# A change to a kernel

A Trainium2 kernel in Tile for eight cores. Each change is traced through the code before it is run; then its result is given, and at the end why.

## The inputs

From the reference program:

~~~python
kernel_name = 'mk_prb_d1_jaxref_r4_74f626'
~~~

The reference program's inputs, by name, type and shape, before any split over the cores:

~~~text
L0_attn_x: bfloat16 [2, 2048, 256]
L0_attn_W_in: bfloat16 [768, 256]
L0_attn_W_out: bfloat16 [256, 256]
L0_ffn_ln_w: bfloat16 [256]
L0_ffn_ln_b: bfloat16 [256]
L0_ffn_router_w: bfloat16 [256, 8]
L0_ffn_gate_w: bfloat16 [8, 256, 512]
L0_ffn_up_w: bfloat16 [8, 256, 512]
L0_ffn_down_w: bfloat16 [8, 512, 256]
L0_ffn_sh_gate: bfloat16 [256, 512]
L0_ffn_sh_up: bfloat16 [256, 512]
L0_ffn_sh_down: bfloat16 [512, 256]
~~~

## The kernel

This version passes the check below.

~~~python
import numpy as np
import ml_dtypes
from concourse import mybir
import concourse.bass as bass
from concourse.libnrt import CoreAddress
from concourse.replica_groups import get_dma_mask_from_physical, logical_to_physical_core_id
BF = mybir.dt.bfloat16
FH = mybir.dt.float16
F32 = mybir.dt.float32
I32 = mybir.dt.int32
U32 = mybir.dt.uint32
AF = mybir.ActivationFunctionType
ALU = mybir.AluOpType
AX = mybir.AxisListType
NT = 4
NE = 8
BS = 64
NOV = 7
NSLOT = (NE + NOV) * BS
R2 = float(np.sqrt(2.0))
def input_shard_spec():
    return {"L0_attn_x": ("core_a", ("core_b", "hbm"), None)}
def _consts():
    j = np.arange(6, dtype=np.float32)
    alpha = (j + 1.0) ** (-1.5)
    tail = np.flip(np.cumsum(np.flip(alpha)))
    b = np.concatenate([np.zeros(1, np.float32), tail[1:].astype(np.float32), np.zeros(5, np.float32)])
    beta = (b / b.sum()).astype(np.float64)[1:6] * np.array([1, 1, 4, 1, 4.0])
    k = np.arange(128)
    ident = np.eye(128)
    strict = (k[:, None] < k[None, :]).astype(np.float64)
    mask = np.ones((128, 256))
    mask[:, :128] = (k[:, None] <= k[None, :])
    sel = np.zeros((128, 4, 65))
    sel[:, 0, [0, 32, 64]] = 1.0 / 256
    sel[:, 1, [0, 32, 64]] = -1.0
    sel[64, 2, 64] = -1.0
    sel[32, 3, 32] = -1.0
    cb = np.concatenate([ident, sel.reshape(128, 260), strict, mask], 1).astype(ml_dtypes.bfloat16)
    rev = np.tile(np.arange(8, 0, -1.0), (128, 1))
    a = np.tile(np.arange(8) * 64.0, (128, 1))
    jthr = np.tile((np.arange(7) + 1) * 64.0, (128, 1))
    jidx = np.tile(np.arange(7) * 1.0, (128, 1))
    one8 = np.ones((128, 8))
    bet = np.tile(np.repeat(beta, 2), (128, 1))
    pcol = k[:, None] + 128.0 * np.arange(8)[None, :]
    bcol = np.zeros((128, 1))
    bcol[:80, 0] = np.repeat(beta, 16)
    betb = np.tile(np.repeat(beta, 16), (128, 1))
    ch = (k[:, None] // 16 == np.arange(8)[None, :]).astype(np.float16)
    neg1 = -np.ones((128, 1))
    cf = np.concatenate([rev, a, jthr, jidx, one8, bet, pcol, bcol, neg1, betb], 1).astype(np.float32)
    msk = np.zeros((8, 128, 8), np.float32)
    for p in range(8):
        for r in range(8):
            if r // 4 == p // 4 and r < p:
                msk[p, :, r] = 1.0
    return cb, ch, cf, msk, beta
def kernel(tc, ins, outs):
    nc = tc.nc
    out = outs[0]
    V, S, G, T = nc.vector, nc.scalar, nc.gpsimd, nc.tensor
    cb_np, ch_np, cf_np, msk_np, beta = _consts()
    cb_d = nc.inline_tensor(cb_np, "cbf")
    ch_d = nc.inline_tensor(ch_np, "cfh")
    cf_d = nc.inline_tensor(cf_np, "cff")
    msk_d = nc.inline_tensor(msk_np, "cmsk")
    groups = [list(range(8))]
    with tc.sbuf_pool(name="sb", bufs=1) as sb, \
         tc.psum_pool(name="pst", bufs=2) as pst, \
         tc.psum_pool(name="psm", bufs=4) as psm, \
         tc.psum_pool(name="psf", bufs=1) as psf, \
         tc.tile_pool(name="dr", bufs=1, space=bass.MemoryType.DRAM) as dr:
        x = sb.tile([128, NT, 256], BF, name="x")
        xin = ins["L0_attn_x"][0].rearrange("(t p) d -> p t d", p=128)
        for h in range(2):
            nc.sync.dma_start(out=x[:, 2 * h:2 * h + 2], in_=xin[:, 2 * h:2 * h + 2])
        ca_ = sb.tile([128, 388], BF, name="ca_")
        nc.scalar.dma_start(out=ca_[:], in_=cb_d[:, 0:388])
        cb = sb.tile([128, 384], BF, name="cb")
        wio = sb.tile([128, 8, 256], BF, name="wio", tag="b4k")
        nc.sync.dma_start(out=wio[:, 0:6], in_=ins["L0_attn_W_in"].rearrange("(c p) d -> p c d", p=128))
        nc.sync.dma_start(out=cb[:], in_=cb_d[:, 388:772])
        rt = sb.tile([128, 2, NE], BF, name="rt")
        lw = sb.tile([128, 2], BF, name="lw")
        lb = sb.tile([128, 2], BF, name="lb")
        nc.sync.dma_start(out=rt[:], in_=ins["L0_ffn_router_w"].rearrange("(k p) e -> p k e", p=128))
        with nc.allow_non_contiguous_dma(reason="two tiny vectors"):
            nc.sync.dma_start(out=lw[:], in_=ins["L0_ffn_ln_w"].rearrange("(k p) -> p k", p=128))
            nc.sync.dma_start(out=lb[:], in_=ins["L0_ffn_ln_b"].rearrange("(k p) -> p k", p=128))
        wbc = sb.tile([128, 256], BF, name="wbc")
        bbc = sb.tile([128, 256], BF, name="bbc")
        nc.sync.dma_start(out=wbc[:], in_=ins["L0_ffn_ln_w"][:].partition_broadcast(128))
        nc.sync.dma_start(out=bbc[:], in_=ins["L0_ffn_ln_b"][:].partition_broadcast(128))
        cf = sb.tile([128, cf_np.shape[1]], F32, name="cf")
        nc.sync.dma_start(out=cf[:], in_=cf_d[:, :])
        ch = sb.tile([128, ch_np.shape[1]], FH, name="ch")
        nc.sync.dma_start(out=ch[:], in_=ch_d[:, :])
        shg = sb.tile([128, 2, 512], BF, name="shg")
        shu = sb.tile([128, 2, 512], BF, name="shu")
        shd = sb.tile([128, 4, 256], BF, name="shd")
        nc.sync.dma_start(out=shg[:], in_=ins["L0_ffn_sh_gate"].rearrange("(k p) f -> p k f", p=128))
        nc.sync.dma_start(out=shu[:], in_=ins["L0_ffn_sh_up"].rearrange("(k p) f -> p k f", p=128))
        nc.sync.dma_start(out=shd[:], in_=ins["L0_ffn_sh_down"].rearrange("(c p) d -> p c d", p=128))
        nc.sync.dma_start(out=wio[:, 6:8], in_=ins["L0_attn_W_out"].rearrange("(c p) d -> p c d", p=128))
        pid = nc.sync.partition_id()
        msk = sb.tile([128, 8], F32, name="msk")
        nc.sync.dma_start(out=msk[:], in_=msk_d[bass.ds(pid, 1)].rearrange("a p r -> (a p) r"))
        W = sb.tile([128, NE, 3072], BF, name="W")
        for e in range(NE):
            nc.sync.dma_start(out=W[:, e, 0:1024].rearrange("p (k f) -> p k f", k=2),
                              in_=ins["L0_ffn_gate_w"][e].rearrange("(k p) f -> p k f", p=128))
            nc.sync.dma_start(out=W[:, e, 1024:2048].rearrange("p (k f) -> p k f", k=2),
                              in_=ins["L0_ffn_up_w"][e].rearrange("(k p) f -> p k f", p=128))
            nc.sync.dma_start(out=W[:, e, 2048:3072].rearrange("p (c d) -> p c d", c=4),
                              in_=ins["L0_ffn_down_w"][e].rearrange("(c p) d -> p c d", p=128))
        ident = ca_[:, 0:128]
        strict = cb[:, 0:128]
        mask = cb[:, 128:384]
        ones = cb[:, 256:384]
        selb = ca_[:, 128:388].rearrange("p (a b) -> p a b", a=4)
        cor = sb.tile([128, 2, 65], FH, name="cor")
        G.tensor_copy(cor[:], selb[:, 2:4])
        identh = sb.tile([128, 128], FH, name="identh")
        identf = sb.tile([128, 128], F32, name="identf")
        iota_ = sb.tile([128, NSLOT], FH, name="iota")
        maskh_ = sb.tile([128, 256], FH, name="maskh")
        iota = iota_[:]
        maskh = maskh_[:]
        onesh = maskh_[:, 128:256]
        o = [0]
        def take(n):
            o[0] += n
            return cf[:, o[0] - n:o[0]]
        rev, cA, jthr, jidx, one8, bet10, pcol, bcol, neg1, betb = [take(n) for n in (8, 8, 7, 7, 8, 10, 8, 1, 1, 80)]
        warm = sb.tile([128, 1], F32, name="warm")
        G.memset(warm[:], 0.0)
        S.activation(warm[:], warm[:], AF.Silu)
        mhalf = sb.tile([128, 2, NT], F32, name="mhalf")
        G.memset(mhalf[:], -0.5)
        Sf = sb.tile([128, NT, 5, 16], F32, name="Sf")
        onesf = sb.tile([128, 1], F32, name="onesf")
        G.memset(onesf[:], 1.0)
        mine = sb.tile([128, 16], F32, name="mine")
        G.memset(mine[:], 0.0)
        F4 = dict(tag="f4", bufs=11)
        wz = sb.tile([128, 512], BF, name="wz", tag="tr")
        V.memset(wz[:], 0.0)
        pf = [psf.tile([128, 2, 256], F32, name=f"pf{i}") for i in range(2)]
        scr = [a[:].rearrange("p a b -> p (a b)") for a in pf]
        def dummy(n):
            for i in range(n):
                T.matmul(scr[1], lhsT=wz[:, 0:128], rhs=wz[:], start=True, stop=True)
        ms = tc.manual_schedule(engines={mybir.EngineType.PE, mybir.EngineType.Pool, mybir.EngineType.DVE, mybir.EngineType.Activation})
        ms.__enter__()
        dummy(6)
        st = sb.tile([128, NT, 6], F32, name="st")
        mv = sb.tile([128, NT, 2], F32, name="mv")
        for t in range(NT):
            V.bn_stats(st[:, t, :], x[:, t, :])
        for t in range(NT):
            V.bn_aggr(mv[:, t, :], st[:, t, :])
        mean = mv[:, :, 0]
        var = mv[:, :, 1]
        v2 = sb.tile([128, 2, NT], F32, name="v2")
        xT = sb.tile([128, 2, 512], BF, name="xT")
        ps = pst.tile([128, 2, 512], BF, name="tp")
        for k in range(2):
            for t in range(NT):
                T.transpose(ps[:, k, t * 128:(t + 1) * 128], x[:, t, k * 128:(k + 1) * 128], ident)
        V.tensor_scalar(v2[:, 0, :], var, 1e-5, None, op0=ALU.add)
        V.tensor_copy(xT[:, 0, :], ps[:, 0, :])
        V.scalar_tensor_tensor(v2[:, 1, :], v2[:, 0, :], 1e-5, var, op0=ALU.mult, op1=ALU.add)
        V.tensor_copy(xT[:, 1, :], ps[:, 1, :])
        rs = sb.tile([128, 2, NT], F32, name="rs")
        G.tensor_tensor(rs[:, 1], v2[:, 1], mhalf[:, 1], op=ALU.pow)
        G.tensor_tensor(rs[:, 0], v2[:, 0], mhalf[:, 0], op=ALU.pow)
        rs4 = sb.tile([128, NT], F32, name="rs4")
        G.tensor_scalar(rs4[:], rs[:, 0], 0.25, None, op0=ALU.mult)
        G.iota(iota, [[1, NSLOT]], base=0, channel_multiplier=0, allow_small_or_imprecise_dtypes=True)
        G.tensor_copy(identf[:], ident)
        G.tensor_copy(identh[:], ident)
        G.tensor_copy(maskh, mask)
        WT = sb.tile([128, 2, 1024], BF, name="WT")
        for k in range(2):
            ps = pst.tile([128, 768], BF, name="tp")
            for c in (2, 3, 4, 5, 0, 1):
                T.transpose(ps[:, c * 128:(c + 1) * 128], wio[:, c, k * 128:(k + 1) * 128], ident)
            if k == 0:
                S.copy(WT[:, k, 0:768], ps[:])
            else:
                V.tensor_copy(WT[:, k, 0:768], ps[:])
        mr = sb.tile([65, 512], FH, name="mr")
        mh = sb.tile([65, 512], FH, name="mh")
        sr = sb.tile([65, 768], FH, name="sr")
        sh_ = sb.tile([65, 768], FH, name="sh_")
        pm = scr[0][0:65, :]
        def rowsum(o_, i, rhs, last):
            for k in range(2):
                T.matmul(o_, lhsT=selb[:, i], rhs=rhs(k), start=(k == 0), stop=(last and k == 1))
        rowsum(pm, 0, lambda k: xT[:, k, :], True)
        pm2_ = psm.tile([128, 512], F32, name="mm")
        pm2 = pm2_[0:65, :]
        rowsum(pm2, 0, lambda k: xT[:, k, :], False)
        S.copy(mh[:], pm)
        HI, LO = 1.0 - 1e-6, -1.0 + 1e-6
        TK = [sb.tile([128, 1024], F32, name=f"TK{p}", **F4) for p in range(5)]
        vv = sb.tile([128, NT, 256], BF, name="vv")
        wr = sb.tile([128, 2, 2, NE], F32, name="wr")
        whl = sb.tile([128, 2, 2, 2, NE], BF, name="whl")
        V.tensor_tensor(wr[:, :, 0], rt[:], lw[:].unsqueeze(2).to_broadcast([128, 2, NE]), op=ALU.mult)
        V.tensor_tensor(wr[:, :, 1], rt[:], lb[:].unsqueeze(2).to_broadcast([128, 2, NE]), op=ALU.mult)
        nf = sb.tile([128, NT, 256], BF, name="nf", tag="nf")
        def z1(t):
            V.tensor_scalar(nf[:, t, :], x[:, t, :], mv[:, t, 0:1], rs[:, 1, t:t + 1], op0=ALU.subtract, op1=ALU.mult)
        V.tensor_copy(whl[:, :, 0], wr[:])
        z1(0)
        V.tensor_tensor(whl[:, :, 1], wr[:], whl[:, :, 0], op=ALU.subtract)
        for t in (1, 2, 3):
            z1(t)
        pkv = []
        def main(t):
            ps = psm.tile([128, 512], F32, name="mm")
            pkv.append(ps)
            for k in range(2):
                T.matmul(ps[:], lhsT=xT[:, k, t * 128:(t + 1) * 128], rhs=WT[:, k, 256:768], start=(k == 0), stop=False)
        def rank3(t):
            ps = pkv[t]
            T.matmul(ps[:], lhsT=mr[:, t * 128:(t + 1) * 128], rhs=sr[:, 256:768], start=False, stop=True)
            S.activation(TK[0][:, t * 256:(t + 1) * 256], ps[:, 0:256], AF.Copy, scale=rs4[:, t:t + 1])
            S.activation(vv[:, t, :], ps[:, 256:512], AF.Copy, scale=rs[:, 0, t:t + 1])
        pw_ = scr[1][0:65, :]
        rowsum(pw_, 1, lambda k: WT[:, k, 256:768], True)
        pr = psm.tile([128, 6, 2, NE], F32, name="mm")
        for t in range(NT):
            for k in range(2):
                T.matmul(pr[:, t], lhsT=xT[:, k, t * 128:(t + 1) * 128], rhs=whl[:, k, :, 0], start=(k == 0), stop=(k == 1))
        for k in range(2):
            T.matmul(pr[:, 4:6], lhsT=ones, rhs=whl[:, k], start=(k == 0), stop=(k == 1))
        S.copy(sh_[:, 256:768], pw_)
        T.matmul(pm2, lhsT=cor[0:65, 0], rhs=mh[:], start=False, stop=True)
        S.copy(mr[:], pm2)
        rowsum(pm, 1, lambda k: WT[:, k, 256:768], False)
        T.matmul(pm, lhsT=cor[0:65, 1], rhs=sh_[:, 256:768], start=False, stop=True)
        S.copy(sr[:, 256:768], pm)
        main(0)
        main(1)
        s1c0 = sb.tile([128, 2, NE], F32, name="s1c0")
        lg = sb.tile([128, NT, NE], F32, name="lg")
        B3 = [128, NT, NE]
        mx = sb.tile([128, NT], F32, name="mx")
        sc = sb.tile([128, NT], F32, name="sc")
        eq = sb.tile([128, NT, NE], F32, name="eq")
        m2 = sb.tile([128, NT], F32, name="m2")
        oh = sb.tile([128, NT, NE], BF, name="oh")
        def nmul(w_, op, a, b):
            V.tensor_tensor(nf[:, a:b], nf[:, a:b], w_[:].unsqueeze(1).to_broadcast([128, b - a, 256]), op=op)
        V.tensor_copy(s1c0[:], pr[:, 4])
        nmul(wbc, ALU.mult, 0, 1)
        V.tensor_tensor(s1c0[:], pr[:, 5], s1c0[:], op=ALU.add)
        nmul(bbc, ALU.add, 0, 1)
        V.tensor_tensor(lg[:], mean.unsqueeze(2).to_broadcast(B3), s1c0[:, 0:1, :].to_broadcast(B3), op=ALU.mult)
        nmul(wbc, ALU.mult, 1, 2)
        V.tensor_tensor(lg[:], pr[:, 0:4, 0, :], lg[:], op=ALU.subtract)
        nmul(bbc, ALU.add, 1, 2)
        V.tensor_tensor(lg[:], pr[:, 0:4, 1, :], lg[:], op=ALU.add)
        nmul(wbc, ALU.mult, 2, 3)
        V.tensor_tensor(lg[:], lg[:], rs[:, 1, :].unsqueeze(2).to_broadcast(B3), op=ALU.mult)
        nmul(bbc, ALU.add, 2, 3)
        V.tensor_tensor(lg[:], lg[:], s1c0[:, 1:2, :].to_broadcast(B3), op=ALU.add)
        nmul(wbc, ALU.mult, 3, 4)
        V.tensor_reduce(mx[:], lg[:], axis=AX.X, op=ALU.max)
        nmul(bbc, ALU.add, 3, 4)
        V.tensor_tensor(eq[:], lg[:], mx[:].unsqueeze(2).to_broadcast(B3), op=ALU.is_equal)
        ra = sb.tile([128, 2, NT], F32, name="ra")
        V.scalar_tensor_tensor(ra[:, 0], mean, -1.0, rs[:, 0], op0=ALU.mult, op1=ALU.mult)
        V.tensor_tensor(eq[:], eq[:], rev.unsqueeze(1).to_broadcast(B3), op=ALU.mult)
        V.tensor_scalar(ra[:, 1], rs[:, 0], 1.0, None, op0=ALU.add)
        V.tensor_reduce(m2[:], eq[:], axis=AX.X, op=ALU.max)
        V.tensor_tensor(oh[:], rev.unsqueeze(1).to_broadcast(B3), m2[:].unsqueeze(2).to_broadcast(B3), op=ALU.is_equal)
        nfT = sb.tile([128, 2, 512], BF, name="nfT")
        rank3(0)
        main(2)
        rank3(1)
        ps = pst.tile([128, 2, 512], BF, name="tp")
        for k in range(2):
            for t in range(NT):
                T.transpose(ps[:, k, t * 128:(t + 1) * 128], nf[:, t, k * 128:(k + 1) * 128], ident)
        V.tensor_copy(nfT[:].rearrange("p k s -> p (k s)"), ps[:].rearrange("p k s -> p (k s)"))
        rank3(2)
        S.activation(sc[:], mx[:], AF.Tanh, scale=0.5)
        V.tensor_scalar(sc[:], sc[:], 0.5, 0.5, op0=ALU.mult, op1=ALU.add)
        main(3)
        rank3(3)
        pk = pst.tile([128, NT + 1, NE], F32, name="tp")
        for t in range(NT):
            T.matmul(pk[:, NT, :], lhsT=ones, rhs=oh[:, t, :], start=(t == 0), stop=(t == NT - 1))
        for t in range(NT):
            for t2 in range(t):
                T.matmul(pk[:, t, :], lhsT=ones, rhs=oh[:, t2, :], start=(t2 == 0), stop=False)
            T.matmul(pk[:, t, :], lhsT=strict, rhs=oh[:, t, :], start=(t == 0), stop=True)
        B7 = [128, NE, NOV]
        B78 = [128, NOV, NE]
        g7 = sb.tile([128, NE, NOV], F32, name="g7")
        g8 = sb.tile([128, NOV, NE], F32, name="g8")
        ob = sb.tile([128, NE], F32, name="ob")
        cum = sb.tile([128, NE], F32, name="cum")
        bv = sb.tile([128, NE], F32, name="bv")
        ab = sb.tile([128, NE], F32, name="ab")
        sl = sb.tile([128, NT, NE], F32, name="sl")
        slf = sb.tile([128, NT], F32, name="slf")
        slh = sb.tile([128, NT], FH, name="slh")
        slb = sb.tile([128, 512], FH, name="slb")
        eb = sb.tile([128, NOV], F32, name="eb")
        ebi = sb.tile([128, NOV], I32, name="ebi")
        ebi2 = sb.tile([128, NOV], I32, name="ebi2")
        V.tensor_scalar(TK[0][:], TK[0][:], HI, LO, op0=ALU.min, op1=ALU.max)
        V.tensor_tensor(g7[:], pk[:, NT, :].unsqueeze(2).to_broadcast(B7), jthr.unsqueeze(1).to_broadcast(B7), op=ALU.is_gt)
        V.tensor_reduce(ob[:], g7[:], axis=AX.X, op=ALU.add)
        V.tensor_tensor_scan(cum[:], one8, ob[:], 0.0, op0=ALU.mult, op1=ALU.add)
        V.tensor_tensor(bv[:], cum[:], ob[:], op=ALU.subtract)
        V.tensor_tensor(g8[:], cum[:].unsqueeze(1).to_broadcast(B78), jidx.unsqueeze(2).to_broadcast(B78), op=ALU.is_le)
        V.tensor_scalar(bv[:], bv[:], 64.0, 448.0, op0=ALU.mult, op1=ALU.add)
        V.tensor_reduce(eb[:], g8[:], axis=AX.X, op=ALU.add)
        V.tensor_tensor(ab[:], cA, bv[:], op=ALU.subtract)
        V.tensor_scalar(ebi[:], eb[:], 7.0, None, op0=ALU.min)
        V.scalar_tensor_tensor(sl[:], pk[:, 0:NT, :], 64.0, ab[:].unsqueeze(1).to_broadcast(B3), op0=ALU.is_lt, op1=ALU.mult)
        V.tensor_tensor(sl[:], pk[:, 0:NT, :], sl[:], op=ALU.add)
        sq = [sb.tile([128, 1024], F32, name=n_, **F4) for n_ in ("sqk", "w4k", "ddk")]
        hs = sb.tile([128, 4, 512], BF, name="hs", **F4)
        sg4 = []
        def shared(c):
            pg = psm.tile([128, 512], F32, name="mm")
            for k in range(2):
                T.matmul(pg[:], lhsT=shg[:, k, c * 128:(c + 1) * 128], rhs=nfT[:, k, :], start=(k == 0), stop=(k == 1))
            pu = psm.tile([128, 512], F32, name="mm")
            for k in range(2):
                T.matmul(pu[:], lhsT=shu[:, k, c * 128:(c + 1) * 128], rhs=nfT[:, k, :], start=(k == 0), stop=(k == 1))
            sg = sb.tile([128, 512], BF, name="sg", tag="sg", bufs=2)
            S.activation(sg[:], pg[:], AF.Silu)
            sg4.append((pu, sg))
        def hsm(c):
            pu, sg = sg4[c]
            V.tensor_tensor(hs[:, c, :], pu[:], sg[:], op=ALU.mult)
        P = sb.tile([128, NT, NSLOT], BF, name="P", tag="P8")
        def perm(t):
            V.tensor_scalar(P[:, t, :], iota, slf[:, t:t + 1], sc[:, t:t + 1], op0=ALU.is_equal, op1=ALU.mult)
        shared(0)
        shared(1)
        S.activation(sq[0][:], TK[0][:], AF.Square, scale=R2)
        hsm(0)
        V.tensor_tensor(sl[:], sl[:], bv[:].unsqueeze(1).to_broadcast(B3), op=ALU.add)
        hsm(1)
        V.tensor_tensor(sl[:], sl[:], oh[:], op=ALU.mult)
        shared(2)
        shared(3)
        V.tensor_scalar(TK[1][:], sq[0][:], -1.0, None, op0=ALU.add)
        V.tensor_reduce(slf[:], sl[:], axis=AX.X, op=ALU.add)
        V.tensor_copy(slh[:], slf[:])
        hsm(2)
        perm(0)
        perm(1)
        hsm(3)
        perm(2)
        perm(3)
        ps = pst.tile([128, 2, 256], BF, name="tp")
        for k in range(2):
            for c in range(2):
                T.transpose(ps[:, k, c * 128:(c + 1) * 128], wio[:, 6 + c, k * 128:(k + 1) * 128], ident)
        S.copy(WT[:, :, 768:1024], ps[:])
        TV = sb.tile([128, 5, NT, 256], BF, name="TV")
        vflat = vv[:].rearrange("p t c -> p (t c)")
        tr = sb.tile([128, 64, 8], F32, name="tr", tag="tr")
        def tv(eng, p):
            eng.tensor_tensor(TV[:, p].rearrange("p t c -> p (t c)"), TK[p][:], vflat, op=ALU.mult)
        def hsumP(p):
            k4 = TK[p][:].rearrange("p (a d) -> p a d", d=16)
            G.tensor_tensor(tr[:], k4[:, :, 0:8], k4[:, :, 8:16], op=ALU.add)
            G.tensor_tensor(tr[:, :, 0:4], tr[:, :, 0:4], tr[:, :, 4:8], op=ALU.add)
            G.tensor_tensor(tr[:, :, 0:2], tr[:, :, 0:2], tr[:, :, 2:4], op=ALU.add)
            t4 = tr[:].rearrange("p (a h) d -> p a h d", h=16)
            G.tensor_tensor(Sf[:, :, p, :], t4[:, :, :, 0], t4[:, :, :, 1], op=ALU.add)
        def hsumV(p):
            V.tensor_reduce(Sf[:, :, p, :], TK[p][:].rearrange("p (a h d) -> p a h d", h=16, d=16), axis=AX.X, op=ALU.add)
        allt = sb.tile([128, 8, 16], F32, name="allt")
        exch = tc.collective(replica_groups=groups, shared_outs=[allt[:]], sems=1)
        cc = exch.__enter__()
        tv(G, 0)
        hsumP(0)
        tv(G, 1)
        hsumP(1)
        def f4(n_, dt=F32):
            return sb.tile([128, 1024], dt, name=n_, **F4)
        TQ = [f4("TQ0"), f4("TQ1"), None, None, None]
        sqq = [f4("sqq"), f4("w4q"), None]
        TQ[2] = f4("TQ2")
        sqq[2] = f4("ddq")
        TQ[3] = f4("TQ3")
        TQ[4] = f4("TQ4")
        TL = [f4(f"TL{p}", FH) for p in range(5)]
        TH = [sb.tile([128, 1024], FH, name=f"TH{p}", tag="th", bufs=5) for p in range(5)]
        pq_ = scr[1][0:65, 0:256]
        rowsum(pq_, 1, lambda k: WT[:, k, 0:256], True)
        pq2 = scr[0][0:65, 0:256]
        rowsum(pq2, 1, lambda k: WT[:, k, 0:256], False)
        S.copy(sh_[:, 0:256], pq_)
        prs = psm.tile([128, 512], F32, name="mm")
        for t in range(NT):
            T.matmul(prs[:, t * 128:(t + 1) * 128], lhsT=rs4[:, t:t + 1].to_broadcast([128, 128]), rhs=identf, start=True, stop=True)
        rbc = sb.tile([128, 512], F32, name="rbc")
        S.copy(rbc[:], prs[:])
        T.matmul(pq2, lhsT=cor[0:65, 1], rhs=sh_[:, 0:256], start=False, stop=True)
        S.copy(sr[:, 0:256], pq2)
        pqs = []
        for h in range(2):
            ps = psm.tile([128, 512], F32, name="mm")
            pqs.append(ps)
            hsl = slice(h * 128, (h + 1) * 128)
            for k in range(2):
                T.matmul(ps[:], lhsT=WT[:, k, hsl], rhs=xT[:, k, :], start=(k == 0), stop=False)
        V.scalar_tensor_tensor(TK[2][:], TK[1][:], -0.5, TK[0][:], op0=ALU.add, op1=ALU.mult)
        for h in range(2):
            hsl = slice(h * 128, (h + 1) * 128)
            T.matmul(pqs[h][:], lhsT=sr[:, hsl], rhs=mr[:], start=False, stop=True)
            V.tensor_tensor(TQ[0][:, h * 512:(h + 1) * 512], pqs[h][:], rbc[:], op=ALU.mult)
        S.activation(sq[1][:], TK[1][:], AF.Square, scale=R2)
        S.activation(TK[3][:], sq[1][:], AF.Identity, bias=neg1, scale=1.0)
        tv(G, 2)
        tv(G, 3)
        V.scalar_tensor_tensor(sq[2][:], sq[1][:], -0.5, TK[1][:], op0=ALU.add, op1=ALU.subtract)
        V.tensor_scalar(TQ[0][:], TQ[0][:], HI, LO, op0=ALU.min, op1=ALU.max)
        V.tensor_tensor(TK[4][:], sq[2][:], TK[0][:], op=ALU.mult)
        tv(V, 4)
        xsT = sb.tile([128, 2, NSLOT], BF, name="xsT")
        for c0, c1 in ((0, 512), (512, NSLOT)):
            for k in range(2):
                ps = psm.tile([128, c1 - c0], F32, name="mm")
                for t in range(NT):
                    T.matmul(ps[:], lhsT=nf[:, t, k * 128:(k + 1) * 128], rhs=P[:, t, c0:c1], start=(t == 0), stop=(t == NT - 1))
                S.copy(xsT[:, k, c0:c1], ps[:])
        psl = pst.tile([128, 512], F32, name="tp")
        for t in range(NT):
            T.matmul(psl[:, t * 128:(t + 1) * 128], lhsT=slh[:, t:t + 1].to_broadcast([128, 128]), rhs=identh[:], start=True, stop=True)
        S.copy(slb[:], psl[:])
        for t in range(NT):
            for c in range(4):
                T.matmul(pf[t // 2][:, t % 2, :], lhsT=hs[:, c, t * 128:(t + 1) * 128], rhs=shd[:, c, :], start=(c == 0 and t % 2 == 0), stop=False)
        def wov(j):
            w_ = sb.tile([128, 3072], BF, name="wov", tag="wov", bufs=3)[:] if j < 3 else W[:, j - 3, :]
            er = nc.sync.value_load((ebi if j < 3 else ebi2)[0:1, j:j + 1], min_val=0, max_val=7)
            nc.sync.dma_start(out=w_[:, 0:1024].rearrange("p (k f) -> p k f", k=2),
                              in_=ins["L0_ffn_gate_w"][bass.ds(er, 1)].rearrange("a (k p) f -> p (a k) f", p=128))
            nc.sync.dma_start(out=w_[:, 1024:2048].rearrange("p (k f) -> p k f", k=2),
                              in_=ins["L0_ffn_up_w"][bass.ds(er, 1)].rearrange("a (k p) f -> p (a k) f", p=128))
            nc.sync.dma_start(out=w_[:, 2048:3072].rearrange("p (c d) -> p c d", c=4),
                              in_=ins["L0_ffn_down_w"][bass.ds(er, 1)].rearrange("a (c p) d -> p (a c) d", p=128))
            return w_
        wo_ = [wov(j) for j in range(3)]
        def wgt(b, o_, n_):
            if b < NE:
                return W[:, b, o_:o_ + n_]
            return wo_[b - NE][:, o_:o_ + n_]
        def gu(i):
            blks = [2 * i, 2 * i + 1] if i < 7 else [14]
            nb = len(blks)
            pg = psm.tile([128, 2, 4, BS], F32, name="mm")
            pu = psm.tile([128, 2, 4, BS], F32, name="mm")
            for pp, off in ((pg, 0), (pu, 1024)):
                for j, b in enumerate(blks):
                    for c in range(4):
                        for k in range(2):
                            T.matmul(pp[:, j, c, :], lhsT=wgt(b, off + k * 512 + c * 128, 128), rhs=xsT[:, k, b * BS:(b + 1) * BS], start=(k == 0), stop=(k == 1))
            sg = sb.tile([128, 2, 4, BS], BF, name="sgr", tag="sg", bufs=2)
            hb = sb.tile([128, 2, 4, BS], BF, name="hb", bufs=2)
            S.activation(sg[:, 0:nb], pg[:, 0:nb], AF.Silu)
            V.tensor_tensor(hb[:, 0:nb], pu[:, 0:nb], sg[:, 0:nb], op=ALU.mult)
            return i, blks, hb
        ysl = []
        PT = sb.tile([128, 8, 512], BF, name="PT", tag="P8")
        def mkpt(*ii):
            for i in ii:
                V.tensor_scalar(PT[:, i, :], slb[:], pcol[:, i:i + 1], None, op0=ALU.is_equal)
        def comb(i, ts=range(NT)):
            n_ = 128 if i < 7 else 64
            for t in ts:
                T.matmul(pf[t // 2][:, t % 2, :], lhsT=PT[0:n_, i, t * 128:(t + 1) * 128], rhs=ysl[i][0:n_, :], start=False, stop=False)
        def down(a):
            i, blks, hb = a
            nb = len(blks)
            py = psm.tile([128, 256], F32, name="mm")
            for c in range(4):
                for j, b in enumerate(blks):
                    T.matmul(py[j * 64:(j + 1) * 64, :], lhsT=hb[:, j, c, :], rhs=wgt(b, 2048 + c * 256, 256), start=(c == 0), stop=(c == 3))
            ys = sb.tile([128, 256], BF, name="ys", bufs=7)
            S.copy(ys[0:64 * nb, :], py[0:64 * nb, :])
            ysl.append(ys)
        base = sb.tile([128, NT, 256], F32, name="base", tag="b4k")
        def bas(t):
            S.activation(base[:, t, :], x[:, t, :], AF.Identity, scale=ra[:, 1, t:t + 1], bias=ra[:, 0, t:t + 1])
        SH = sb.tile([128, NT, 80], FH, name="SH")
        SL = sb.tile([128, NT, 80], FH, name="SL")
        Sb = sb.tile([128, NT, 80], F32, name="Sb", tag="tr")
        carB = sb.tile([128, 16], F32, name="carB")
        tot_ = []
        def tots(c0, t0):
            if not tot_:
                tot_.append(psm.tile([128, 32], F32, name="mm"))
            for p in range(5):
                for h in range(2):
                    j = c0 + p * 2 + h
                    for t in (0, 1):
                        T.matmul(tot_[0][:, j:j + 1], lhsT=TV[:, p, t0 + t, h * 128:(h + 1) * 128], rhs=ones[:, 0:1], start=(t == 0), stop=(t == 1))
        hsumV(2)
        hsumP(3)
        b0 = gu(0)
        hsumV(4)
        bas(0)
        bas(1)
        S.activation(sqq[0][:], TQ[0][:], AF.Square, scale=R2)
        b1 = gu(1)
        tots(0, 0)
        down(b0)
        tots(16, 2)
        S.copy(TH[0][:], TQ[0][:])
        G.tensor_tensor(Sb[:], Sf[:].rearrange("p t a b -> p t (a b)"), betb.unsqueeze(1).to_broadcast([128, NT, 80]), op=ALU.mult)
        G.tensor_copy(SH[:], Sb[:])
        G.tensor_tensor(SL[:], Sb[:], SH[:], op=ALU.subtract)
        b2 = gu(2)
        for t in range(NT):
            T.matmul(tot_[0][0:80, 26:27], lhsT=Sf[:, t].rearrange("p a b -> p (a b)"), rhs=onesf[:], start=(t == 0), stop=(t == NT - 1))
        totA = sb.tile([128, 10], F32, name="totA")
        V.tensor_copy(totA[:], tot_[0][:, 0:10])
        V.tensor_tensor(mine[:, 0:10], tot_[0][:, 16:26], totA[:], op=ALU.add)
        V.tensor_copy(mine[0:80, 10:11], tot_[0][0:80, 26:27])
        V.tensor_tensor(carB[:, 0:10], totA[:], bet10, op=ALU.mult)
        V.tensor_copy(ebi2[:], ebi[:])
        (recv,) = cc.sems
        inc = cc.remote_dma_broadcast_einops(allt[:], mine[:], remote_sem=recv, repeat="R p f -> S p R f")
        cc.wait_inc(recv, inc, acquire=[allt[:]])
        exch.__exit__(None, None, None)
        down(b1)
        wo_ += [wov(j) for j in range(3, 7)]
        bas(2)
        bas(3)
        V.tensor_scalar(TQ[1][:], sqq[0][:], -1.0, None, op0=ALU.add)
        S.activation(sqq[1][:], TQ[1][:], AF.Square, scale=R2)
        V.scalar_tensor_tensor(TQ[2][:], TQ[1][:], -0.5, TQ[0][:], op0=ALU.add, op1=ALU.mult)
        b3 = gu(3)
        S.copy(TH[1][:], TQ[1][:])
        G.tensor_tensor(TL[0][:], TQ[0][:], TH[0][:], op=ALU.subtract)
        G.tensor_tensor(TL[1][:], TQ[1][:], TH[1][:], op=ALU.subtract)
        V.scalar_tensor_tensor(sqq[2][:], sqq[1][:], -0.5, TQ[1][:], op0=ALU.add, op1=ALU.subtract)
        down(b2)
        ksc = sb.tile([128, NT, 80], F32, name="ksc", **F4)
        psk = pst.tile([128, NT, 80], F32, name="tp")
        for s_ in (SH, SL):
            T.matmul(psk[:], lhsT=maskh[:, 0:128], rhs=s_[:], start=(s_ is SH), stop=False)
            for t in range(NT - 1):
                T.matmul(psk[:, t + 1:NT, :], lhsT=onesh, rhs=s_[:, t:t + 1, :].to_broadcast([128, NT - 1 - t, 80]), start=False, stop=False)
        cm = sb.tile([128, 16, 8], F32, name="cm")
        V.tensor_tensor(cm[:], allt[:].rearrange("p r f -> p f r"), msk[:].unsqueeze(1).to_broadcast([128, 16, 8]), op=ALU.mult)
        car = sb.tile([128, 16], F32, name="car")
        V.tensor_reduce(car[:], cm[:], axis=AX.X, op=ALU.add)
        V.tensor_tensor(car[:, 0:10], car[:, 0:10], bet10, op=ALU.mult)
        V.tensor_tensor(carB[:, 0:10], carB[:, 0:10], car[:, 0:10], op=ALU.add)
        V.tensor_tensor(car[:, 10:11], car[:, 10:11], bcol, op=ALU.mult)
        cdh = sb.tile([128, 1], FH, name="cdh")
        cdl = sb.tile([128, 1], FH, name="cdl")
        V.tensor_copy(cdh[:], car[:, 10:11])
        V.tensor_tensor(cdl[:], car[:, 10:11], cdh[:], op=ALU.subtract)
        b4 = gu(4)
        S.copy(TH[2][:], TQ[2][:])
        G.tensor_tensor(TL[2][:], TQ[2][:], TH[2][:], op=ALU.subtract)
        down(b3)
        psq = pst.tile([128, NT, 5, 16], F32, name="tp")
        def qsum(p):
            for t in range(NT):
                for h in range(2):
                    for Tq in (TH, TL):
                        T.matmul(psq[:, t, p, h * 8:h * 8 + 8], lhsT=Tq[p][:, h * 512 + t * 128:h * 512 + t * 128 + 128], rhs=ch[:], start=(Tq is TH), stop=(Tq is TL))
        accs = [None, None]
        pend, pacc = [], []
        def numer(p, hf):
            t0 = 2 * hf
            ca = carB if hf else car
            pc = psm.tile([128, 2, 256], F32, name="mm")
            for h in range(2):
                hsl = slice(h * 128, (h + 1) * 128)
                T.matmul(pc[:, h, :], lhsT=TV[:, p, t0, hsl], rhs=mask[:, 0:256], start=True, stop=False)
                T.matmul(pc[:, h, 128:256], lhsT=TV[:, p, t0 + 1, hsl], rhs=mask[:, 0:128], start=False, stop=True)
            cs = sb.tile([128, 2, 256], BF, name="cs", bufs=3)
            for h in range(2):
                j = p * 2 + h
                S.activation(cs[:, h, :], pc[:, h, :], AF.Identity, bias=ca[:, j:j + 1], scale=float(beta[p]))
            pend.append((p, hf, cs))
            if len(pend) > 1:
                flush()
        def addup():
            while pacc:
                hf, pr_ = pacc.pop(0)
                V.tensor_tensor(accs[hf][:], accs[hf][:], pr_[:], op=ALU.add)
        def flush():
            p, hf, cs = pend.pop(0)
            pr_ = sb.tile([128, 2, 256], BF, name="prod", bufs=6)
            (G if hf and p < 3 else V).tensor_tensor(pr_[:], TH[p][:].rearrange("p (h s) -> p h s", h=2)[:, :, hf * 256:hf * 256 + 256], cs[:], op=ALU.mult)
            addup()
            if p == 0:
                accs[hf] = pr_
            else:
                pacc.append((hf, pr_))
        def prb(hf):
            pb = pst.tile([128, 2, 256], F32, name="tp")
            for h in range(2):
                for t in range(2):
                    T.matmul(pb[:, h, t * 128:(t + 1) * 128], lhsT=rdx[:, 2 * hf + t, h * 8:(h + 1) * 8, :].rearrange("p a b -> p (a b)"), rhs=ident, start=True, stop=True)
            return pb
        def norm(hf, pb):
            oT = sb.tile([128, 2, 256], BF, name="oT", bufs=2)
            V.tensor_tensor(oT[:], accs[hf][:], pb[:], op=ALU.mult)
            return oT
        def proj(hf, oT, dst):
            for t in range(2):
                for h in range(2):
                    T.matmul(pf[hf][:, t, :], lhsT=oT[:, h, t * 128:(t + 1) * 128], rhs=WT[:, h, 768:1024], start=False, stop=(h == 1 and t == 1))
            for t in range(2):
                V.tensor_tensor(dst[:, 2 * hf + t, :], pf[hf][:, t, :], base[:, 2 * hf + t, :], op=ALU.add)
        numer(0, 0)
        S.activation(TQ[3][:], sqq[1][:], AF.Identity, bias=neg1, scale=1.0)
        V.tensor_tensor(TQ[4][:], sqq[2][:], TQ[0][:], op=ALU.mult)
        V.tensor_copy(TH[3][:], TQ[3][:])
        G.tensor_tensor(TL[3][:], TQ[3][:], TH[3][:], op=ALU.subtract)
        b5 = gu(5)
        numer(1, 0)
        down(b4)
        V.tensor_copy(TH[4][:], TQ[4][:])
        G.tensor_tensor(TL[4][:], TQ[4][:], TH[4][:], op=ALU.subtract)
        for c_ in (cdh, cdl):
            T.matmul(psk[:], lhsT=c_[0:80, :].to_broadcast([80, 128]), rhs=identh[0:80, 0:80].unsqueeze(1).to_broadcast([80, NT, 80]), start=False, stop=(c_ is cdl))
        S.copy(ksc[:], psk[:])
        numer(2, 0)
        mkpt(0, 1)
        qsum(0)
        numer(3, 0)
        down(b5)
        qsum(1)
        numer(4, 0)
        mkpt(2, 3)
        qsum(2)
        b6 = gu(6)
        numer(0, 1)
        qsum(3)
        qsum(4)
        dpr = sb.tile([128, NT, 5, 16], F32, name="dpr", **F4)
        rd = sb.tile([128, NT, 16], F32, name="rd")
        V.tensor_tensor(dpr[:], psq[:], ksc[:].rearrange("p t (a b) -> p t a b", a=5), op=ALU.mult)
        V.tensor_reduce(rd[:], dpr[:].rearrange("p t a b -> p t b a"), axis=AX.X, op=ALU.add)
        V.tensor_scalar(rd[:], rd[:], 1e-7, None, op0=ALU.add)
        V.reciprocal(rd[:], rd[:])
        rdx = sb.tile([128, NT, 16, 16], BF, name="rdx", **F4)
        V.tensor_copy(rdx[:], rd[:].unsqueeze(3).to_broadcast([128, NT, 16, 16]))
        numer(1, 1)
        down(b6)
        comb(0)
        comb(1)
        b7 = gu(7)
        numer(2, 1)
        mkpt(4, 5, 6, 7)
        comb(2)
        comb(3)
        down(b7)
        numer(3, 1)
        pbA = prb(0)
        oTA = norm(0, pbA)
        pbB = prb(1)
        rdB = sb.tile([128, 2, 256], BF, name="rdB", tag="rbc")
        fin = sb.tile([128, NT, 256], BF, name="fin", tag="nf")
        numer(4, 1)
        S.copy(rdB[:], pbB[:])
        for i in range(4, 8):
            comb(i, (0, 1))
        flush()
        addup()
        proj(0, oTA, fin)
        for i in range(4, 8):
            comb(i, (2, 3))
        oTB = norm(1, rdB)
        proj(1, oTB, fin)
        every = [sb.tile([128, 8, 256], BF, name=f"every{t}", **F4) for t in range(NT)]
        ov = out.rearrange("b s d -> (b s) d").rearrange("(r t p) d -> t p r d", r=8, p=128)
        with tc.collective(replica_groups=groups, shared_outs=[e_[:] for e_ in every], sems=NT) as cc:
            for arm in tc.SwitchCoreId([mybir.EngineType.Pool, mybir.EngineType.SP], n=128):
                rank = arm.logical % 8
                phys = [logical_to_physical_core_id(arm.logical - rank + r, arm.node_id_4) for r in range(8)]
                masks = [get_dma_mask_from_physical(phys[r], phys[0]) for r in range(8)]
                root = CoreAddress.from_physical(phys[0])
                if rank == 0:
                    cc.wait_entry_barrier(synchronizes=[])
                for t in range(NT):
                    if rank == 0:
                        cc.wait_inc(cc.sems[t], sum(m.bit_count() for m in masks[1:]), acquire=[every[t][:]])
                        nc.sync.dma_start(out=ov[t][:, 0], in_=fin[:, t])
                        nc.sync.dma_start(out=ov[t][:, 1:8], in_=every[t][:, 1:8])
                    else:
                        cc.remote_dma(every[t][:, rank], fin[:, t], remote_sem=cc.sems[t], pid=root.pnc, routing_id=root.rid,
                                      dma_engine_mask=masks[rank])
        ms.__exit__(None, None, None)
~~~

## The check

Each version is built for the chip and then run in the instruction-level simulator with its race detector on. The run must end, and the outputs must be finite and agree with the reference within bounds. A version can fail by a data race, a semaphore race, a deadlock, NaN or inf, wrong values, a read of memory that it has not written, or a refusal by the build. The simulator fills memory that was never written with NaN and refuses most reads of bytes that still belong to an earlier tile. Tile gives a tile its slot at its first write; tiles of one tag take their slots in the order in which the code first writes them, while other ready work may be reordered; a deadlock over slots is found when the kernel is built.

## Change 1, to the kernel above

~~~diff
--- before.py
+++ after.py
@@ -43,13 +43,12 @@
     jidx = np.tile(np.arange(7) * 1.0, (128, 1))
     one8 = np.ones((128, 8))
     bet = np.tile(np.repeat(beta, 2), (128, 1))
-    pcol = k[:, None] + 128.0 * np.arange(8)[None, :]
     bcol = np.zeros((128, 1))
     bcol[:80, 0] = np.repeat(beta, 16)
     betb = np.tile(np.repeat(beta, 16), (128, 1))
     ch = (k[:, None] // 16 == np.arange(8)[None, :]).astype(np.float16)
     neg1 = -np.ones((128, 1))
-    cf = np.concatenate([rev, a, jthr, jidx, one8, bet, pcol, bcol, neg1, betb], 1).astype(np.float32)
+    cf = np.concatenate([rev, a, jthr, jidx, one8, bet, bcol, neg1, betb], 1).astype(np.float32)
     msk = np.zeros((8, 128, 8), np.float32)
     for p in range(8):
         for r in range(8):
@@ -132,7 +131,7 @@
         def take(n):
             o[0] += n
             return cf[:, o[0] - n:o[0]]
-        rev, cA, jthr, jidx, one8, bet10, pcol, bcol, neg1, betb = [take(n) for n in (8, 8, 7, 7, 8, 10, 8, 1, 1, 80)]
+        rev, cA, jthr, jidx, one8, bet10, bcol, neg1, betb = [take(n) for n in (8, 8, 7, 7, 8, 10, 1, 1, 80)]
         warm = sb.tile([128, 1], F32, name="warm")
         G.memset(warm[:], 0.0)
         S.activation(warm[:], warm[:], AF.Silu)
@@ -309,8 +308,7 @@
         ab = sb.tile([128, NE], F32, name="ab")
         sl = sb.tile([128, NT, NE], F32, name="sl")
         slf = sb.tile([128, NT], F32, name="slf")
-        slh = sb.tile([128, NT], FH, name="slh")
-        slb = sb.tile([128, 512], FH, name="slb")
+        slu = sb.tile([128, NT], U32, name="slu")
         eb = sb.tile([128, NOV], F32, name="eb")
         ebi = sb.tile([128, NOV], I32, name="ebi")
         ebi2 = sb.tile([128, NOV], I32, name="ebi2")
@@ -356,7 +354,7 @@
         shared(3)
         V.tensor_scalar(TK[1][:], sq[0][:], -1.0, None, op0=ALU.add)
         V.tensor_reduce(slf[:], sl[:], axis=AX.X, op=ALU.add)
-        V.tensor_copy(slh[:], slf[:])
+        V.tensor_copy(slu[:], slf[:])
         hsm(2)
         perm(0)
         perm(1)
@@ -438,10 +436,6 @@
                 for t in range(NT):
                     T.matmul(ps[:], lhsT=nf[:, t, k * 128:(k + 1) * 128], rhs=P[:, t, c0:c1], start=(t == 0), stop=(t == NT - 1))
                 S.copy(xsT[:, k, c0:c1], ps[:])
-        psl = pst.tile([128, 512], F32, name="tp")
-        for t in range(NT):
-            T.matmul(psl[:, t * 128:(t + 1) * 128], lhsT=slh[:, t:t + 1].to_broadcast([128, 128]), rhs=identh[:], start=True, stop=True)
-        S.copy(slb[:], psl[:])
         for t in range(NT):
             for c in range(4):
                 T.matmul(pf[t // 2][:, t % 2, :], lhsT=hs[:, c, t * 128:(t + 1) * 128], rhs=shd[:, c, :], start=(c == 0 and t % 2 == 0), stop=False)
@@ -476,14 +470,11 @@
             V.tensor_tensor(hb[:, 0:nb], pu[:, 0:nb], sg[:, 0:nb], op=ALU.mult)
             return i, blks, hb
         ysl = []
-        PT = sb.tile([128, 8, 512], BF, name="PT", tag="P8")
-        def mkpt(*ii):
-            for i in ii:
-                V.tensor_scalar(PT[:, i, :], slb[:], pcol[:, i:i + 1], None, op0=ALU.is_equal)
-        def comb(i, ts=range(NT)):
-            n_ = 128 if i < 7 else 64
-            for t in ts:
-                T.matmul(pf[t // 2][:, t % 2, :], lhsT=PT[0:n_, i, t * 128:(t + 1) * 128], rhs=ysl[i][0:n_, :], start=False, stop=False)
+        y_d = dr.tile([NSLOT, 256], BF, name="y_d")
+        def store():
+            while ysl:
+                i, nb, ys = ysl.pop(0)
+                nc.sync.dma_start(out=y_d[128 * i:128 * i + 64 * nb, :], in_=ys[0:64 * nb, :])
         def down(a):
             i, blks, hb = a
             nb = len(blks)
@@ -493,7 +484,7 @@
                     T.matmul(py[j * 64:(j + 1) * 64, :], lhsT=hb[:, j, c, :], rhs=wgt(b, 2048 + c * 256, 256), start=(c == 0), stop=(c == 3))
             ys = sb.tile([128, 256], BF, name="ys", bufs=7)
             S.copy(ys[0:64 * nb, :], py[0:64 * nb, :])
-            ysl.append(ys)
+            ysl.append((i, nb, ys))
         base = sb.tile([128, NT, 256], F32, name="base", tag="b4k")
         def bas(t):
             S.activation(base[:, t, :], x[:, t, :], AF.Identity, scale=ra[:, 1, t:t + 1], bias=ra[:, 0, t:t + 1])
@@ -595,19 +586,26 @@
             pend.append((p, hf, cs))
             if len(pend) > 1:
                 flush()
+        bprod = []
         def addup():
             while pacc:
-                hf, pr_ = pacc.pop(0)
-                V.tensor_tensor(accs[hf][:], accs[hf][:], pr_[:], op=ALU.add)
+                V.tensor_tensor(accs[0][:], accs[0][:], pacc.pop(0)[:], op=ALU.add)
+        def accB(a, b):
+            if a == 0:
+                accs[1] = psm.tile([128, 2, 256], F32, name="mm")
+            for p in range(a, b):
+                T.matmul(accs[1][:], lhsT=ident, rhs=bprod[p][:], start=(p == 0), stop=(p == 4))
         def flush():
             p, hf, cs = pend.pop(0)
             pr_ = sb.tile([128, 2, 256], BF, name="prod", bufs=6)
             (G if hf and p < 3 else V).tensor_tensor(pr_[:], TH[p][:].rearrange("p (h s) -> p h s", h=2)[:, :, hf * 256:hf * 256 + 256], cs[:], op=ALU.mult)
             addup()
-            if p == 0:
-                accs[hf] = pr_
+            if hf:
+                bprod.append(pr_)
+            elif p == 0:
+                accs[0] = pr_
             else:
-                pacc.append((hf, pr_))
+                pacc.append(pr_)
         def prb(hf):
             pb = pst.tile([128, 2, 256], F32, name="tp")
             for h in range(2):
@@ -621,7 +619,9 @@
         def proj(hf, oT, dst):
             for t in range(2):
                 for h in range(2):
-                    T.matmul(pf[hf][:, t, :], lhsT=oT[:, h, t * 128:(t + 1) * 128], rhs=WT[:, h, 768:1024], start=False, stop=(h == 1 and t == 1))
+                    T.matmul(pf[hf][:, t, :], lhsT=oT[:, h, t * 128:(t + 1) * 128], rhs=WT[:, h, 768:1024], start=False, stop=False)
+            for t in range(2):
+                T.matmul(pf[hf][:, t, :], lhsT=ident, rhs=yg[:, 2 * hf + t, :], start=False, stop=(t == 1))
             for t in range(2):
                 V.tensor_tensor(dst[:, 2 * hf + t, :], pf[hf][:, t, :], base[:, 2 * hf + t, :], op=ALU.add)
         numer(0, 0)
@@ -632,23 +632,28 @@
         b5 = gu(5)
         numer(1, 0)
         down(b4)
-        V.tensor_copy(TH[4][:], TQ[4][:])
+        S.copy(TH[4][:], TQ[4][:])
         G.tensor_tensor(TL[4][:], TQ[4][:], TH[4][:], op=ALU.subtract)
         for c_ in (cdh, cdl):
             T.matmul(psk[:], lhsT=c_[0:80, :].to_broadcast([80, 128]), rhs=identh[0:80, 0:80].unsqueeze(1).to_broadcast([80, NT, 80]), start=False, stop=(c_ is cdl))
         S.copy(ksc[:], psk[:])
         numer(2, 0)
-        mkpt(0, 1)
         qsum(0)
         numer(3, 0)
         down(b5)
+        store()
         qsum(1)
         numer(4, 0)
-        mkpt(2, 3)
         qsum(2)
         b6 = gu(6)
         numer(0, 1)
+        b7 = gu(7)
+        down(b6)
+        store()
         qsum(3)
+        numer(1, 1)
+        down(b7)
+        store()
         qsum(4)
         dpr = sb.tile([128, NT, 5, 16], F32, name="dpr", **F4)
         rd = sb.tile([128, NT, 16], F32, name="rd")
@@ -658,32 +663,23 @@
         V.reciprocal(rd[:], rd[:])
         rdx = sb.tile([128, NT, 16, 16], BF, name="rdx", **F4)
         V.tensor_copy(rdx[:], rd[:].unsqueeze(3).to_broadcast([128, NT, 16, 16]))
-        numer(1, 1)
-        down(b6)
-        comb(0)
-        comb(1)
-        b7 = gu(7)
         numer(2, 1)
-        mkpt(4, 5, 6, 7)
-        comb(2)
-        comb(3)
-        down(b7)
         numer(3, 1)
+        yg = sb.tile([128, NT, 256], BF, name="yg", tag="rbc")
+        for t in range(NT):
+            G.indirect_dma_start(out=yg[:, t, :], out_offset=None, in_=y_d[:, :],
+                                 in_offset=bass.IndirectOffsetOnAxis(ap=slu[:, t:t + 1], axis=0))
+        numer(4, 1)
         pbA = prb(0)
         oTA = norm(0, pbA)
         pbB = prb(1)
-        rdB = sb.tile([128, 2, 256], BF, name="rdB", tag="rbc")
+        rdB = sb.tile([128, 2, 256], BF, name="rdB")
         fin = sb.tile([128, NT, 256], BF, name="fin", tag="nf")
-        numer(4, 1)
         S.copy(rdB[:], pbB[:])
-        for i in range(4, 8):
-            comb(i, (0, 1))
         flush()
-        addup()
+        accB(0, 5)
+        oTB = norm(1, rdB)
         proj(0, oTA, fin)
-        for i in range(4, 8):
-            comb(i, (2, 3))
-        oTB = norm(1, rdB)
         proj(1, oTB, fin)
         every = [sb.tile([128, 8, 256], BF, name=f"every{t}", **F4) for t in range(NT)]
         ov = out.rearrange("b s d -> (b s) d").rearrange("(r t p) d -> t p r d", r=8, p=128)
~~~

### Trace

1. The diff in order:
 - `pcol` leaves `cf` and the `take` list, so the columns behind it shift.
 - `slh` and `slb` go. `slu` [128,4] U32 arrives, written by `V.tensor_copy(slu[:], slf[:])`.
 - `psl` (one `tp` tile) and its copy go.
 - `PT`, `mkpt` and `comb` go. `y_d` [960,256] in DRAM and `store()` arrive, and `ysl` holds tuples.
 - `addup` serves half 0 only. `accB` sums half 1 in a `mm` PSUM tile, and `flush` feeds `bprod`.
 - `proj` adds `yg` through `ident`, and the stop flag moves there.
 - `TH[4]` is copied by ScalarE. `gu(7)`, `down(b6)` and `down(b7)` move earlier, and `store()` is called three times.
 - `yg` takes tag `rbc`, filled by four indirect DMAs. `rdB` gets its own tag. `numer(4,1)`, `norm(1)` and `proj(0)` move.

2. Constants. The concatenation is now rev 8, a 8, jthr 7, jidx 7, one8 8, bet 10, bcol 1, neg1 1, betb 80, which is 130 columns. The `take` tuple reads 8, 8, 7, 7, 8, 10, 1, 1, 80, the same order and sum. The tile is sized by `cf_np.shape[1]`. No shown line still reads `pcol`, `slb`, `slh`, `PT` or `comb`. Closed.

3. Does the index name the right row? For pos < 64, `sl` becomes e*64 - bv + pos + bv = 64e + pos. For pos 64 and up it is pos + 64*(cum-ob) + 448, so pos 64 in the first overflow block gives 512. The one-hot multiply and the sum leave one value, an integer below 960, exact in fp32 and in U32. Column t of `slu` holds token t*128+p on partition p. On the other side, `down` puts block j of pair i at partitions 64j, and `store` sends partition q to row 128*i+q. Slot 64b+r with b = 2i+j is therefore row 128i+64j+r. The two numberings agree.

4. Is every row of `y_d` written before the gather? The first `store()` follows `down(b5)`, when `ysl` holds i = 0..5: rows 0 to 767. The second sends i = 6, rows 768 to 895. The third sends i = 7 with nb = 1, rows 896 to 959, from `ys[0:64, :]`, exactly what that `S.copy` wrote. Rows 0 to 959 are all covered. Empty slots hold zeros, since their `P` columns are zero.

5. What orders the stores against the gathers? The stores are HWDGE transfers and the gathers come from Pool, and the Trainium skill's DMA page says a shared engine or queue orders nothing between two DMAs; only the full completion count does. `y_d` is a pool tile, the stores write slices of it, and each gather reads `y_d[:, :]`, which overlaps all eight. The dependency tracker therefore makes each gather wait on their completions. The offsets come from `slu`, written once and long before on VectorE. The destination `yg[:, t, :]` is distinct per t and has 128 rows of 512 bytes. The matmul on `yg` is a tracked reader. No unordered pair appears.

6. Slots of `ys`: eight tiles, seven buffers. The eighth is written in `down(b7)` and needs a stored tile back. The first `store()` comes earlier in the code, after `down(b5)`, and its sources come from ScalarE copies already issued. Could SP be stuck ahead of them on `wov(3..6)`? Those overwrite `W[:, 0:4]`, last read by `gu(0)`, `gu(1)`, `down(b0)`, `down(b1)`, all earlier on PE. No cycle forms.

7. Earlier `gu(7)`: block 14 reads `wo_[6]`, which is `W[:, 3]` refilled by `wov(6)`, issued after `down(b1)`. `hb` has two buffers: at `gu(7)` the live ones are b6 and b7, b5 having been consumed by `down(b5)`. `mm` has four banks: `numer(0,1)` takes one, `gu(7)` two, `down(b6)` one, and each is drained by ScalarE or VectorE work standing earlier in the order. This ends without a conflict.

8. `prod` has six buffers and ten tiles. Tiles 0 to 4 are half 0, 5 to 9 half 1. Tile 0 is `accs[0]` until `norm(0)`. Tile 4 is added in the flush of (0,1), inside `numer(1,1)`, so 1 to 4 are free afterwards. The half-1 tiles now all stay until `accB(0, 5)`. When tile 8 is written in `numer(4,1)`, live are 0, 5, 6, 7 and 8: five. Tile 9 is written in the last `flush()`, after `norm(0)`; even with tile 0 counted that is six. Does a strict rotation matter, with tile 6 forced onto slot 0? In the passing code tile 6 was added on VectorE before `norm(0)` read tile 0, which a rotation would have deadlocked, so slots come from a free pool. It fits.

9. `accB`: five matmuls with `ident` as bf16 weights, 512 bf16 columns, output [128,2,256] fp32, which is 2048 bytes and one bank. `start` is set at p = 0 and `stop` at p = 4, in a bank of its own. All five entries exist: `numer(4,1)` flushes (3,1) and the final `flush()` appends (4,1). `norm(1, rdB)` has one PSUM input and one SBUF input, inside the PSUM page's limit of one PSUM tensor input for VectorE. `norm(0)` has `accs[0]` in SBUF and `pbA` in PSUM. Half 0 is complete by `numer(1,1)`, so dropping the last `addup()` loses nothing.

10. `proj`: `pf[hf]` was opened by the shared expert with `start` once per bank. Projection and `yg` matmuls all use `start=False`, so they add. The order in `pf[0]` is four projections, then `yg` t = 0, then t = 1 with stop, then the VectorE reads; meanwhile PE goes on in `pf[1]`, another bank. The combine term, formerly one-hot times bf16 `ys`, is now the same bf16 row times identity.

11. `tp` ring: without `psl` the sequence goes from the output-weight transposes to `psk`, `psq`, `pbA`, `pbB`. `psk` is drained by `ksc`, `psq` by `dpr`, before `pbA` and `pbB` need banks. Two buffers suffice.

12. Tag `rbc`: `rbc` is 512*4 = 2048 bytes, and `yg` is 4*256*2 = 2048. The last reads of `rbc` are the two `TQ[0]` products, far earlier. SBUF: `P8` falls from 8192 to 7680, `slb` gives back 1024, `rdB` adds 1024; no growth. `TH[4]` on ScalarE reads `TQ[4]`, written earlier by VectorE, and Pool waits on it.

13. The Pool queue blocks at the gathers until block 14 is stored. That store depends only on PE, ScalarE, VectorE and SP work ahead of any need for Pool's later work: after the gathers Pool has no half-1 product left, since p = 3 and 4 run on VectorE.

14. Weighing: no fault was found. The riskiest new access is the gather from `y_d`, closed by `in_=y_d[:, :]` overlapping all eight stores and by the 960 rows adding up. The residue is builder handling of the indirect read from a DRAM tile. The forecast is a pass.

Verdict before the run: it passes the check (chance of passing: 82 in 100).

### Result

The version passed the check.

## Why change 1 passed

A near version produced NaN or inf:

~~~text
concourse.bass_interp.WorkerFailure: Worker process crashed during simulation: 1 (exit code 1), 2 (exit code 1), 3 (exit code 1), 4 (exit code 1), 8 (exit code 1)
Worker 1 raised bass_rust.NonfiniteError: y_d_603 has 4608 nan elements, 14.0625% of the runs that the gather moves
(The other workers' errors are in this exception's `raised`, and on stderr.)
~~~

From that version to this one:

~~~diff
--- before.py
+++ after.py
@@ -486,6 +486,4 @@
             S.copy(ys[0:64 * nb, :], py[0:64 * nb, :])
             ysl.append((i, nb, ys))
-            if len(ysl) > 2:
-                store()
         base = sb.tile([128, NT, 256], F32, name="base", tag="b4k")
         def bas(t):
@@ -644,4 +642,5 @@
         numer(3, 0)
         down(b5)
+        store()
         qsum(1)
         numer(4, 0)
@@ -651,7 +650,9 @@
         b7 = gu(7)
         down(b6)
+        store()
         qsum(3)
         numer(1, 1)
         down(b7)
+        store()
         qsum(4)
         dpr = sb.tile([128, NT, 5, 16], F32, name="dpr", **F4)
~~~

The gather may reach any row of `y_d` that a token's slot names, so all 960 rows must be stored before it. That holds through where `store()` is called. `store()` empties `ysl`. Called after `down(b5)` it sends i = 0 to 5, rows 0 to 767. After `down(b6)` it sends rows 768 to 895, and after `down(b7)` rows 896 to 959. All three calls precede `G.indirect_dma_start`, and `in_=y_d[:, :]` overlaps every store, so the tracker has those writes to wait for.

The near version stored only inside `down`, under `if len(ysl) > 2:`. Eight appends trip it after i = 2 and after i = 5. Entries 6 and 7 stay in the list, so rows 768 to 959, blocks 12 to 14, are never written.

The message fits. One gather moves 128 * 256 = 32768 elements, and 4608 of them, 14.0625%, are NaN. That equals 18 whole rows of 256, likely tokens placed in those three overflow blocks. Five workers crashed; only worker 1's error is printed.

The rule comes from the check: memory never written holds NaN. What a chip would return from those rows was not run.

The trace in hindsight. The forecast was right, and step 4 decided it: its row-by-row count of the three `store()` calls is the very point the near version gets wrong. One clause of step 13 is too narrow: the store of block 14 does not depend only on PE, ScalarE, VectorE and SP work. It also waits on Pool work, such as `rs`, from which `nf` is made, and `TL[3]`, which `qsum(3)` reads on PE before `down(b7)`. All of that stands ahead of the gathers in Pool's order, so the step's conclusion holds. The pass settles, for the simulator, the doubt left in step 14 about the indirect read from a DRAM tile. Step 5 took the tracker's ordering of the `y_d` stores before the gathers from the overlap of slices. Step 8's free pool of slots was inferred from the earlier kernel's order of `prod` tiles; the build's success agrees with it. None of this was tried on a chip.

To carry over. When results are queued in a list and flushed in batches to a DRAM buffer that a gather later indexes, count the flushes by hand to the last entry and check that the remainder is stored before the gather.
